# A change to a kernel

A Trainium2 kernel in raw Bass. Each change is traced through the code before it is run; then its result is given, and at the end why.

## The kernel

This version passes the check below. Parts that the changes do not touch are left out, as marked.

~~~python
from contextlib import ExitStack, contextmanager
import concourse.bass as bass
from concourse import mybir
from concourse.alu_op_type import AluOpType as ALU
P = 128
B, N, C = 2, 1024, 128
TOK = B * N
NT = TOK // P
QT_N = N // P
H, DH = 16, 8
SPLIT = 3
KR = SPLIT * SPLIT * DH
E, DFF, TOPK = 8, 512, 2
CAP = -(-5 * TOK * TOPK // (4 * E))
FT = DFF // P
CH = 512
NCH = TOK // CH
TC = CH // P
EPS_LN = 1e-5
EPS_MOE = 1.1920929e-07
SLOTS = CAP // P
# ... lines 22 to 27 stand in the diff
FAR = 1e30
F32 = mybir.dt.float32
BF16 = mybir.dt.bfloat16
U32 = mybir.dt.uint32
ACT = mybir.ActivationFunctionType
AX = mybir.AxisListType.X
SCORE_SCALE = DH ** -0.5
class Chain:
    def __init__(self, eng, sem):
        self.eng, self.sem, self.n = eng, sem, 0
    def __call__(self, ins):
        self.n += 1
        ins.then_inc(self.sem, 1)
        self.eng.wait_ge(self.sem, self.n)
class Phase:
    def __init__(self, nc, tag):
        self.nc, self.tag, self.ctx, self.sems = nc, tag, ExitStack(), []
    def sb(self, name, shape, dt=F32):
        return self.ctx.enter_context(self.nc.sbuf_tensor(f"{self.tag}_{name}", shape, dt))
    def pb(self, name, shape, dt=F32):
        return self.ctx.enter_context(self.nc.psum_tensor(f"{self.tag}_{name}", shape, dt))
    def sem(self, name):
        s = self.nc.alloc_semaphore(f"{self.tag}_{name}")
        self.sems.append(s)
        return s
@contextmanager
def phase(nc, tag):
    ph = Phase(nc, tag)
    yield ph
    nc.clear_and_free_semaphores(ph.sems)
    nc.all_engine_barrier()
    ph.ctx.close()
def spread(ap, shape):
    return ap.to_broadcast(shape)
def layer_norm(nc, tag, src, dst=None, add_to=None):
    with phase(nc, tag) as ph:
        normed = ph.sb("normed", [P, NT, C]) if dst is None else dst
        stats, agg = ph.sb("stats", [P, NT, 6]), ph.sb("agg", [P, NT, 2])
        var, rstd = ph.sb("var", [P, NT]), ph.sb("rstd", [P, NT])
        s_var, s_std, s_own = ph.sem("var"), ph.sem("std"), ph.sem("own")
        with nc.Block() as block:
            @block.vector
            def _(dve):
# ... lines 71 to 77 left out
                nc.vector.tensor_scalar(var[:], agg[:, :, 1], EPS_LN, None, ALU.add).then_inc(s_var, 1)
                dve.wait_ge(s_std, 1)
                own(nc.vector.reciprocal(rstd[:], var[:]))
                for t in range(NT):
                    last = nc.vector.tensor_scalar(normed[:, t, :], src[:, t, :], agg[:, t, 0:1], rstd[:, t:t + 1],
                                                   ALU.subtract, ALU.mult)
                own(last)
                if add_to is not None:
                    own(nc.vector.tensor_tensor(add_to[:], add_to[:], normed[:], ALU.add))
            @block.scalar
            def _(act):
                act.wait_ge(s_var, 1)
                nc.scalar.activation(var[:], var[:], ACT.Sqrt).then_inc(s_std, 1)
def split(nc, own, f, parts):
    for i in range(SPLIT):
# ... lines 93 to 99 stand in the diff
    with phase(nc, tag) as ph:
        xT = ph.sb("xT", [P, 2, P])
        f = ph.sb("f", [P, 2, nf])
        parts = ph.sb("parts", [P, 2, SPLIT, nf], BF16)
        Qx = ph.sb("Qx", [P, 2, H, SPLIT, SPLIT, DH], BF16)
        Kx = ph.sb("Kx", [P, 2, nk, SPLIT, SPLIT, DH], BF16)
        psT = ph.pb("psT", [P, 2, 512])
        psQ = ph.pb("psQ", [P, 2, 512])
        psX = ph.pb("psX", [P, 4, 8, P], BF16)
        (s_t, s_xT, s_qkv, s_pm, s_pre, s_v, s_f, s_split, s_qx, s_kx, s_xq, s_xk, s_eq, s_ek, s_own) = (
            ph.sem(n) for n in "t xT qkv pm pre v f split qx kx xq xk eq ek own".split())
        with nc.Block() as block:
            @block.tensor
            def _(pe):
                def rows(n):
                    s = n % 2
                    if n >= 2:
                        pe.wait_ge(s_pre if pre else s_xT, n - 1)
                    nc.tensor.transpose(psT[:, s, 0:P], xn[:, b * QT_N + n, :], idf[:]).then_inc(s_t, 1)
# ... lines 119 to 121 left out
                    nc.tensor.matmul(psQ[:, s, 0:width], xT[:, s, :], w[:], start=True, stop=True).then_inc(s_qkv, 1)
                    if pre:
                        nc.tensor.matmul(psT[:, s, P:2 * P], pre[0][:], xT[:, s, :], start=True, stop=True).then_inc(s_pm, 1)
# ... lines 125 to 144 left out
            def _(act):
                for n in range(QT_N + 1):
                    s = n % 2
                    if n < QT_N:
                        act.wait_ge(s_t, n + 1)
                        nc.scalar.activation(xT[:, s, :], psT[:, s, 0:P], ACT.Copy).then_inc(s_xT, 1)
                        act.wait_ge(s_f, n + 1)
                        nc.scalar.activation(V[:, n, :, 0:DH], psQ[:, s, wide + kw:width].rearrange("p (g d) -> p g d", d=DH),
                                             ACT.Copy).then_inc(s_v, 1)
                        if pre:
                            act.wait_ge(s_pm, n + 1)
                            nc.scalar.activation(pre[2][:, n * P:(n + 1) * P], psT[:, s, P:2 * P], ACT.Silu,
                                                 bias=pre[1][:, 0:1]).then_inc(s_pre, 1)
                    if n:
                        act.wait_ge(s_xq, n)
                        nc.scalar.activation(QT[0:KR, :, (n - 1) * P:n * P], psX[0:KR, 0:2].rearrange("p a h t -> p (a h) t"),
                                             ACT.Copy).then_inc(s_eq, 1)
            @block.vector
            def _(dve):
                own = Chain(dve, s_own)
                for n in range(QT_N + 1):
# ... lines 166 to 172 stand in the diff
                                                            psQ[:, s, wide:wide + kw], efar[:, j, :], ALU.add))
                        nc.vector.tensor_copy(f[:, s, wide:wide + kw], psQ[:, s, wide:wide + kw]).then_inc(s_f, 1)
                        dve.wait_ge(s_f, n + 1)
                        if n >= 2:
                            dve.wait_ge(s_kx, n - 1)
                        split(nc, own, f[:, s, :], parts[:, s])
                        nc.vector.engine_nop().then_inc(s_split, 1)
                        if n >= 2:
                            dve.wait_ge(s_xq, n - 1)
                        for i in range(SPLIT):
                            last = nc.vector.tensor_copy(
                                Qx[:, s, :, i], spread(parts[:, s, i, 0:wide].rearrange("p (h d) -> p h d", d=DH).unsqueeze(2),
                                                       [P, H, SPLIT, DH]))
                        last.then_inc(s_qx, 1)
                    if n:
                        dve.wait_ge(s_xk, n)
                        nc.vector.tensor_copy(
                            KT[0:KR, :, (n - 1) * P:n * P],
                            psX[0:KR, 2:4].rearrange("p a h t -> p (a h) t")[:, 0:nk, :]).then_inc(s_ek, 1)
# ... lines 192 to 203 left out
def shared_logits(nc, tag, preT, negpi, L):
    with phase(nc, tag) as ph:
        ps = ph.pb("ps", [P, 2, N])
        s_mm, s_even, s_odd = ph.sem("mm"), ph.sem("even"), ph.sem("odd")
        with nc.Block() as block:
            @block.tensor
            def _(pe):
                for t in range(QT_N):
                    if t >= 2:
                        pe.wait_ge(s_odd if t % 2 else s_even, t // 2)
                    for c in range(N // 512):
                        last = nc.tensor.matmul(ps[:, t % 2, c * 512:(c + 1) * 512], preT[:, t * P:(t + 1) * P],
                                                preT[:, c * 512:(c + 1) * 512], start=True, stop=True)
                    last.then_inc(s_mm, 1)
            @block.scalar
            def _(act):
                for t in range(0, QT_N, 2):
                    act.wait_ge(s_mm, t + 1)
                    nc.scalar.activation(L[:, t, :], ps[:, 0, :], ACT.Copy, scale=negpi[:, 0:1]).then_inc(s_even, 1)
            @block.vector
            def _(dve):
                for t in range(1, QT_N, 2):
                    dve.wait_ge(s_mm, t + 1)
                    nc.vector.tensor_scalar(L[:, t, :], ps[:, 1, :], negpi[:, 0:1], None, ALU.mult).then_inc(s_odd, 1)
def attend(nc, tag, b, QT, KT, gkv, V, A, attn, con, segments, rel=None):
    GS = 4
    RPT = H // gkv
    idf, fold = con["idf"], con["fold"]
    with phase(nc, tag) as ph:
        Z = ph.sb("Z", [P, 2, N])
        Pt = ph.sb("Pt", [P, 2, N])
        m = ph.sb("m", [P, 2])
        touch = ph.sb("touch", [P, 3, QT_N])
        touchv = ph.sb("touchv", [P, 1])
        rz = ph.sb("rz", [P, GS])
        Vh = ph.sb("Vh", [P, QT_N, 32])
        Os = ph.sb("Os", [P, 2, GS * P])
        psS = ph.pb("psS", [P, N])
        psT = ph.pb("psT", [P, 2, N // 2])
        psO = ph.pb("psO", [P, 2, GS * P])
        psF = ph.pb("psF", [P, GS, P])
        (s_s, s_z, s_sub, s_t, s_exp, s_pv, s_vh, s_os, s_f, s_rz, s_div, s_clear) = (
            ph.sem(n) for n in "s z sub t exp pv vh os f rz div clear".split())
        if rel:
            EBT, scratch = rel
            rows = ph.sb("rows", [P, 4, BAND])
            psE = ph.pb("psE", [P, BAND])
            s_e, s_rows = ph.sem("e"), ph.sem("rows")
            s_wr = [ph.sem(f"wr{i}") for i in range(4)]
            s_bias = [ph.sem(f"bias{i}") for i in range(QT_N)]
        with nc.Block() as block:
            @block.tensor
            def _(pe):
                def scores(h, qt, u):
                    if not (type(u) is int and u == 0):
                        pe.wait_ge(s_z, u)
                    for var, k0, k1 in segments(qt):
                        kh = h if gkv == H else var * gkv + h // RPT
                        last = nc.tensor.matmul(psS[:, k0:k1], QT[0:KR, h, qt * P:(qt + 1) * P], KT[0:KR, kh, k0:k1],
                                                start=True, stop=True)
                    last.then_inc(s_s, 1)
                def relative(h, qt, v):
                    if not (type(v) is int and v == 0):
                        pe.wait_ge(s_rows, v)
                    nc.tensor.matmul(psE[:], QT[0:KR, h, qt * P:(qt + 1) * P], EBT[0:KR, :], start=True, stop=True).then_inc(s_e, 1)
                def values(h, qt, u, first):
# ... lines 270 to 280 left out
                def to_rows(h, g, first=False):
                    pe.wait_ge(s_os, h * 2 + (g + 1))
                    if not first:
                        pe.wait_ge(s_div, h * 2 + g)
                    for t in range(GS):
                        last = nc.tensor.matmul(psF[:, t, 0:DH + 1], Os[:, g, t * P:(t + 1) * P], fold[:], start=True, stop=True)
                    last.then_inc(s_f, 1)
                def head(h, first=False, final=False):
                    for qt in range(QT_N):
                        u = h * QT_N + qt
                        pe.wait_ge(s_sub, u + 1)
                        for half in range(2):
                            if not (first and qt == 0):
                                pe.wait_ge(s_exp, u * 2 + (half - 1))
                            for k in range(4):
                                kt = half * 4 + k
# ... lines 297 to 324 left out
            def _(dve):
                def copy_out(h, g):
                    dve.wait_ge(s_pv, h * QT_N + (g + 1) * GS)
                    nc.vector.tensor_copy(Os[:, g, :], psO[:, g, :]).then_inc(s_os, 1)
                def divide(h, g):
                    dve.wait_ge(s_f, h * 2 + (g + 1))
                    nc.vector.reciprocal(rz[:], psF[:, :, DH]).then_inc(s_rz, 1)
                    dve.wait_ge(s_rz, h * 2 + (g + 1))
                    nc.vector.tensor_tensor(attn[:, b * QT_N + g * GS:b * QT_N + (g + 1) * GS, bass.ts(h, DH)], psF[:, :, 0:DH],
                                            spread(rz[:].unsqueeze(2), [P, GS, DH]), ALU.mult).then_inc(s_div, 1)
# ... lines 335 to 377 left out
            def _(act):
                def gather(v, slot, reuse):
                    if reuse is not None:
                        act.wait_ge(s_wr[slot], reuse)
                    act.wait_ge(s_e, v + 1)
                    nc.scalar.activation(rows[:, slot, :], psE[:], ACT.Copy).then_inc(s_rows, 1)
# ... lines 384 to 398 left out
            if rel:
                @block.sync
                def _(sp):
                    def store(h, qt):
                        sp.wait_ge(s_rows, h * QT_N + (qt + 1))
                        sp.dma_start(scratch[qt], rows[:, qt % 4, :]).then_inc(s_wr[qt % 4], 16)
                    def fetch(h, qt):
                        sp.wait_ge(s_wr[qt % 4], h * 32 + (16 if qt < 4 else 32))
                        lo, hi = max(qt - 1, 0), min(qt + 2, QT_N)
                        src = scratch[qt]
                        skew = bass.AP(src.tensor, src.offset + 255 - P * (qt - lo), [[BAND - 1, P], [1, (hi - lo) * P]])
                        sp.dma_start(A[:, qt, lo * P:hi * P], skew).then_inc(s_bias[qt], 16)
                    def head(h, first=False):
                        for qt in range(QT_N):
                            store(h, qt)
                            if qt >= 2:
                                fetch(h, qt - 2)
                            elif not first:
                                fetch(h - 1, qt - 2 + QT_N)
                    head(0, first=True)
                    with sp.Fori(1, H) as h:
                        head(h)
                    for qt in (QT_N - 2, QT_N - 1):
# ... lines 422 to 427 stand in the diff
        psT = ph.pb("psT", [P, 2, CH])
        psY = ph.pb("psY", [P, 2, TC, C])
        s_t, s_aT, s_y, s_out, s_own = (ph.sem(n) for n in "t aT y out own".split())
        with nc.Block() as block:
            @block.tensor
            def _(pe):
                for g in range(NCH + 1):
                    if g < NCH:
                        for t in range(TC):
                            last = nc.tensor.transpose(psT[:, g % 2, t * P:(t + 1) * P], attn[:, g * TC + t, :], idf[:])
# ... lines 438 to 447 left out
            def _(act):
                for g in range(NCH):
                    act.wait_ge(s_t, g + 1)
                    if g >= 2:
                        act.wait_ge(s_y, g - 1)
                    nc.scalar.activation(aT[:, g % 2, :], psT[:, g % 2, :], ACT.Copy).then_inc(s_aT, 1)
# ... lines 454 to 465 left out
def to_columns(nc, tag, xn, hT, idf, router=None, logits=None):
    with phase(nc, tag) as ph:
        psT = ph.pb("psT", [P, 2, CH])
        psL = ph.pb("psL", [P, NT, E])
        s_t, s_h, s_l, s_done = (ph.sem(n) for n in "t h l done".split())
# ... lines 471 to 485 left out
            def _(act):
                for g in range(NCH):
                    act.wait_ge(s_t, g + 1)
                    nc.scalar.activation(hT[:, g * CH:(g + 1) * CH], psT[:, g % 2, :], ACT.Copy).then_inc(s_h, 1)
            if router is not None:
                @block.vector
                def _(dve):
                    dve.wait_ge(s_l, 1)
                    nc.vector.tensor_copy(logits[:], psL[:]).then_inc(s_done, 1)
def sparse_experts(nc, tag, logits, xr, y, con, wp, wg, wo, W1, W2, primitives, logit_rows, logit_all, xin, ydr, s_init):
    full = [P, NT, E]
    flat = "p t e -> p (t e)"
    with phase(nc, tag) as ph:
# ... lines 499 to 501 left out
        wide = ph.sb("wide", [P, NT, E, HI])
        col, junk = ph.sb("col", [P, TOK]), ph.sb("junk", [P, TOK])
        ok, thr, cnt, hot, lo, unit, step, tmp = (ph.sb(n, [P, 1]) for n in "ok thr cnt hot lo unit step tmp".split())
# ... lines 505 to 508 left out
        left = ph.sb("left", [P, E])
# ... lines 510 to 524 left out
        psO = ph.pb("psO", [P, 1024])
# ... lines 526 to 530 left out
        (s_own, s_exp, s_arg, s_wide, s_col, s_ok, s_n, s_thr, s_cmp, s_pre, s_kept, s_place) = (
            ph.sem(n) for n in "own exp arg wide col ok n thr cmp pre kept place".split())
# ... lines 533 to 536 left out
        s_t, s_h, s_pg, s_sg, s_ye, s_o, s_oe, s_add = (ph.sem(n) for n in "t h pg sg ye o oe add".split())
        rev, jfac, onehot0, blk, sub, ones, sel16 = (con[n] for n in "rev jfac j blk below ones sel16".split())
        idf, dump, slot0, again = con["idf"], con["dump"], con["slot0"], con["again"]
# ... lines 540 to 544 left out
        with nc.Block() as block:
            @block.sync
            def _(sp):
# ... lines 548 to 552 left out
                def rows(e):
# ... lines 554 to 573 left out
            def _(dve):
# ... lines 575 to 584 left out
                for k in range(TOPK):
                    one = pick[:, k]
# ... lines 587 to 811 left out
def feed_forward(nc, tag, hT, W1, W2, y):
    with phase(nc, tag) as ph:
# ... lines 814 to 816 left out
        s_h, s_g, s_y, s_out = (ph.sem(n) for n in "h g y out".split())
        with nc.Block() as block:
# ... lines 819 to 838 left out
            def _(act):
                for c in range(NCH):
                    if c >= 2:
                        act.wait_ge(s_y, c - 1)
                    for f in range(FT):
                        act.wait_ge(s_h, c * FT + f + 1)
                        nc.scalar.activation(g[:, c % 2, f, :], psH[:, f % 2, :], ACT.Gelu_apprx_tanh).then_inc(s_g, 1)
            @block.vector
            def _(dve):
                for c in range(NCH):
                    dve.wait_ge(s_y, c + 1)
                    nc.vector.tensor_copy(y[:, c * TC:(c + 1) * TC, :], psY[:, c % 2]).then_inc(s_out, 1)
def sandwich(nc: bass.Bass, x, wqkv0, wpre, bpre, wproj, bproj, pi, router, moe_pre, moe_gate, moe_post,
             wqkv1, wo1, far, band, a1, b1, a2, b2, logit_rows, logit_all, con_f, out):
    keep = ExitStack()
    sb = lambda name, shape, dt=F32: keep.enter_context(nc.sbuf_tensor(name, shape, dt))
    scratch = nc.dram_tensor("relative_rows", (QT_N, P, BAND), F32, kind="Internal").ap()
    x_rows = x.rearrange("(t p) c -> p t c", p=P)
    out_rows = out.rearrange("(t p) c -> p t c", p=P)
    X, y, hT = sb("X", [P, NT, C]), sb("y", [P, NT, C]), sb("hT", [P, TOK])
    W1, W2 = sb("W1", [P, DFF]), sb("W2", [P, FT, C])
    idf, idb = sb("idf", [P, P]), sb("idb", [P, P], BF16)
# ... lines 861 to 867 stand in the diff
    xin = nc.dram_tensor("expert_rows", (E * CAP + P, XC), F32, kind="Internal").ap()
    ydr = nc.dram_tensor("token_sums", (TOK + CAP, C), F32, kind="Internal").ap()
    zp = sb("zp", [P, SLOTS, XC])
# ... lines 871 to 877 stand in the diff
                sp.dma_start(X[:], x_rows).then_inc(s_x, 16)
# ... lines 879 to 884 stand in the diff
                n = 0
                for t, val in ((idf, 0.0), (idb, 0.0), (blk, 1.0), (below, 1.0), (ones, 1.0)):
                    g.memset(t[:], val).then_inc(s_id, 1)
                    n += 1
                pool.wait_ge(s_id, n)
                for t in (idf, idb):
                    g.affine_select(out=t[:], in_=t[:], compare_op=ALU.not_equal, fill=1.0, base=0,
                                    pattern=[[-1, P]], channel_multiplier=1).then_inc(s_id, 1)
                    n += 1
                g.affine_select(out=below[:], in_=below[:], compare_op=ALU.is_gt, fill=0.0, base=0,
                                pattern=[[1, P]], channel_multiplier=-1).then_inc(s_id, 1)
                n += 1
                view = blk[:].rearrange("p (a r) -> p a r", r=HI)
                g.affine_select(out=view, in_=view, compare_op=ALU.is_ge, fill=0.0, base=0,
                                pattern=[[-HI, P // HI], [0, HI]], channel_multiplier=1).then_inc(s_id, 1)
                n += 1
                pool.wait_ge(s_id, n)
                g.affine_select(out=view, in_=view, compare_op=ALU.is_gt, fill=0.0, base=HI,
                                pattern=[[HI, P // HI], [0, HI]], channel_multiplier=-1).then_inc(s_id, 1)
                g.memset(zp[:], 0.0).then_inc(s_id, 1)
                pool.wait_ge(s_id, n + 2)
                g.iota(zp[:].bitcast(U32)[:, :, XC - 1], [[1, SLOTS]], base=TOK, channel_multiplier=SLOTS).then_inc(s_id, 1)
                g.memset(again[:], 1.0).then_inc(s_id, 1)
                g.iota(placei[:, 0:1], [[0, 1]], base=E * CAP, channel_multiplier=1).then_inc(s_id, 1)
                g.iota(placei[:, 1:1 + E], [[CAP, E]], base=0, channel_multiplier=0).then_inc(s_id, 1)
                pool.wait_ge(s_id, n + 6)
                g.memset(again[:, :, 0:1], 0.0).then_inc(s_id, 1)
                g.tensor_copy(place[:], placei[:]).then_inc(s_id, 1)
                pool.wait_ge(s_id, n + 8)
    with phase(nc, "a0") as ph:
        xn = ph.sb("xn", [P, NT, C])
# ... lines 916 to 920 left out
            def _(sp):
                for dst, src in ((w, wqkv0), (wp, wpre), (wo, wproj), (bp, bpre), (bo, bproj), (npi, pi)):
                    sp.dma_start(dst[:], src).then_inc(s_in, 16)
                sp.dma_start(xin[0:E * CAP].rearrange("(e p j) c -> p e (j c)", e=E, j=SLOTS),
                             spread(zp[:].rearrange("p j c -> p (j c)").unsqueeze(1), [P, E, SLOTS * XC])).then_inc(s_init, 16)
                sp.dma_start(ydr.rearrange("(a p) c -> p a c", p=P), spread(zp[:, 0:1, 0:C], [P, (TOK + CAP) // P, C])).then_inc(s_init, 16)
                sp.wait_ge(s_in, 96)
            @block.vector
            def _(dve):
                dve.wait_ge(s_in, 96)
                nc.vector.tensor_scalar(npi[:], npi[:], -(C ** -0.5), None, ALU.mult).then_inc(s_pi, 1)
                dve.wait_ge(s_pi, 1)
        layer_norm(nc, "n0", X, dst=xn)
        for b in range(B):
            with phase(nc, f"a0b{b}") as pb_:
                QT, KT = pb_.sb("QT", [P, H, N], BF16), pb_.sb("KT", [P, H, N], BF16)
                V = pb_.sb("V", [P, QT_N, H, DH + 1])
                L = pb_.sb("L", [P, QT_N, N])
                preT = pb_.sb("preT", [P, N])
                s_one = pb_.sem("one")
                with nc.Block() as block:
                    @block.gpsimd
                    def _(pool):
                        nc.gpsimd.memset(V[:, :, :, DH:DH + 1], 1.0).then_inc(s_one, 1)
                        pool.wait_ge(s_one, 1)
# ... lines 946 to 950 left out
    with phase(nc, "e") as ph:
        xr = ph.sb("xr", [P, NT, XC])
        xn = xr[:, :, 0:C]
        logits = ph.sb("logits", [P, NT, E])
        s_ids = ph.sem("ids")
        with nc.Block() as block:
            @block.gpsimd
            def _(pool):
                nc.gpsimd.iota(xr[:].bitcast(U32)[:, :, XC - 1], [[P, NT]], base=0, channel_multiplier=1).then_inc(s_ids, 1)
                pool.wait_ge(s_ids, 1)
        layer_norm(nc, "n1", X, dst=xn)
        to_columns(nc, "c1", xn, hT, idf, router=rt, logits=logits)
# ... lines 963 to 969 stand in the diff
        ef = ph.sb("ef", [P, 2, GKV * DH])
        eb = ph.sb("eb", [P, BAND // P, DH])
        ebp = ph.sb("ebp", [P, SPLIT, BAND // P, DH], BF16)
        ebx = ph.sb("ebx", [P, BAND // P, SPLIT, SPLIT, DH], BF16)
        EBT = ph.sb("EBT", [P, BAND], BF16)
        with phase(nc, "band") as pw:
            psB = pw.pb("psB", [P, BAND // P, P], BF16)
            s_in, s_own, s_x, s_t = (pw.sem(n) for n in "in own x t".split())
            with nc.Block() as block:
                @block.sync
                def _(sp):
                    for dst, src in ((eb[:], band.rearrange("(t p) d -> p t d", p=P)), (w[:], wqkv1), (wo[:], wo1),
                                     (ef[:], far.rearrange("p (a k) -> p a k", a=2))):
                        sp.dma_start(dst, src).then_inc(s_in, 16)
                    sp.wait_ge(s_in, 64)
                @block.vector
                def _(dve):
                    own = Chain(dve, s_own)
                    dve.wait_ge(s_in, 64)
                    split(nc, own, eb[:], ebp)
                    for j in range(SPLIT):
                        last = nc.vector.tensor_copy(ebx[:, :, :, j], spread(ebp[:, j].unsqueeze(2), [P, BAND // P, SPLIT, DH]))
                    last.then_inc(s_x, 1)
                    dve.wait_ge(s_t, 1)
                    own(nc.vector.tensor_copy(EBT[0:KR, :], psB[0:KR].rearrange("p t k -> p (t k)")))
                @block.tensor
                def _(pe):
                    pe.wait_ge(s_x, 1)
                    for t in range(BAND // P):
                        last = nc.tensor.transpose(psB[0:KR, t, :], ebx[:, t].rearrange("p i j d -> p (i j d)"), idb[:])
                    last.then_inc(s_t, 1)
        layer_norm(nc, "n2", X, dst=xn)
        def segments(qt):
            cuts = [0, max(qt - 1, 0) * P, min(qt + 2, QT_N) * P, N]
            found = []
            for var, k0, k1 in ((1, cuts[0], cuts[1]), (0, cuts[1], cuts[2]), (2, cuts[2], cuts[3])):
                for a, z in ((k0, min(k1, 512)), (max(k0, 512), k1)):
                    if a < z:
                        found.append((var, a, z))
            return found
        for b in range(B):
# ... lines 1011 to 1029 stand in the diff
        xn = ph.sb("xn", [P, NT, C])
        layer_norm(nc, "n3", X, dst=xn)
        to_columns(nc, "c3", xn, hT, idf)
        feed_forward(nc, "g3", hT, W1, W2, y)
        layer_norm(nc, "m3", y, add_to=X)
    with phase(nc, "store") as ph:
        s_out = ph.sem("out")
        with nc.Block() as block:
            @block.sync
            def _(sp):
                sp.dma_start(out_rows, X[:]).then_inc(s_out, 16)
                sp.wait_ge(s_out, 16)
    keep.close()
def kernel(**inputs):
# ... lines 1044 to 1048 left out
    rel = a["L1_attn_E"]
    last = rel.shape[0] - 1
    band = rel[np.clip(255 - np.arange(BAND), -(last // 2), last // 2) + last // 2]
    groups = a["L1_attn_Wk"].shape[0] // heads
    far = np.concatenate([np.tile(rel[last], groups), np.tile(rel[0], groups)])
# ... lines 1054 to 1085 left out
    for name, v in ins.items():
        v = np.ascontiguousarray(v)
        arrays[f"in_{name}"] = v
        args.append(nc.dram_tensor(f"in_{name}", v.shape, mybir.dt.from_np(v.dtype), kind="ExternalInput").ap())
    args.append(nc.dram_tensor("out_x", (TOK, C), F32, kind="ExternalOutput").ap())
# ... lines 1091 to 1093 left out
~~~

## The check

Each version is built for the chip and then run in the instruction-level simulator with its race detector on. The run must end, and the outputs must be finite and agree with the reference within bounds. A version can fail by a data race, a semaphore race, a deadlock, NaN or inf, wrong values, a read of memory that it has not written, or a refusal by the build. The simulator fills memory that was never written with NaN and refuses most reads of bytes that still belong to an earlier tile.

## Change 1, to the kernel above

~~~diff
--- before.py
+++ after.py
@@ -22,6 +22,7 @@
 HALF = CAP // 2
 XC = C + E + 1
 BAND = 512
+GKV = 4
 RANK_ROWS = 32 * 64
 KT_C = RANK_ROWS // P
 HI = 16
@@ -93,7 +94,7 @@
         own(nc.vector.tensor_copy(parts[:, i], f))
         if i < SPLIT - 1:
             own(nc.vector.tensor_tensor(f, f, parts[:, i], ALU.subtract))
-def project(nc, tag, b, xn, w, gkv, QT, KT, V, idf, idb, pre=None, efar=None):
+def project(nc, tag, b, xn, w, gkv, QT, KT, V, idf, idb, pre=None, efar=None, scale=-SCORE_SCALE):
     nvar = 3 if efar is not None else 1
     wide, kw = H * DH, gkv * DH
     nf, nk, width = wide + nvar * kw, nvar * gkv, wide + 2 * kw
@@ -166,7 +167,7 @@
                     s = n % 2
                     if n < QT_N:
                         dve.wait_ge(s_qkv, n + 1)
-                        own(nc.vector.tensor_scalar(f[:, s, 0:wide], psQ[:, s, 0:wide], -SCORE_SCALE, None, ALU.mult))
+                        own(nc.vector.tensor_scalar(f[:, s, 0:wide], psQ[:, s, 0:wide], scale, None, ALU.mult))
                         if efar is not None:
                             for j in range(2):
                                 own(nc.vector.tensor_tensor(f[:, s, wide + (j + 1) * kw:wide + (j + 2) * kw],
@@ -422,6 +423,301 @@
                         fetch(H - 1, qt)
                     for qt in range(QT_N):
                         sp.wait_ge(s_bias[qt], 16 * H)
+def attend_direct(nc, tag, b, QT, KT, V, attn, con, segments, EBT, scratch):
+    GROUPS, J, GRP = (H // 4) * QT_N, 4, 4
+    TILES = GROUPS * J
+    W, BW, KM = DH + 1, 3 * P, KR + SPLIT
+    ZR, AR, MR, PR, RR = 3, 8, 4, 4, 3
+    idf, idb, fold = con["idf"], con["idb"], con["fold4"]
+    lo = lambda qt: max(qt - 1, 0) * P
+    hi = lambda qt: min(qt + 2, QT_N) * P
+    band = lambda qt: [kt for kt in range(QT_N) if lo(qt) <= kt * P < hi(qt)]
+    off = lambda qt: [kt for kt in range(QT_N) if kt not in band(qt)]
+    order = lambda qt: band(qt) + off(qt)
+    def item(G, i):
+        return G * 9 + (i if i < 4 else i + 1)
+    def extra(G):
+        return (G - 1) * 9 + 4 if G else -1
+    with phase(nc, tag) as ph:
+        rows = ph.sb("rows", [P, 4, BAND])
+        A = ph.sb("A", [P, AR, BW])
+        Zb = ph.sb("Zb", [P, ZR, J, BW])
+        mm = ph.sb("mm", [P, AR, 4])
+        m = ph.sb("m", [P, ZR, J])
+        left = ph.sb("left", [P, ZR, J])
+        mp = ph.sb("mp", [P, ZR, SPLIT, J], BF16)
+        mr = ph.sb("mr", [P, 2, P], BF16)
+        Pt = ph.sb("Pt", [P, PR, J * P])
+        Vh = ph.sb("Vh", [P, QT_N, GKV, 32])
+        Os = ph.sb("Os", [P, GRP * P])
+        rz = ph.sb("rz", [P, GRP, J])
+        touch = ph.sb("touch", [P, 2, AR])
+        psS = ph.pb("psS", [P, 3, 512])
+        psE = ph.pb("psE", [P, BAND])
+        psT = ph.pb("psT", [P, RR, J * P])
+        psO = ph.pb("psO", [P, GRP * P])
+        (s_e, s_rows, s_s, s_h, s_m, s_sub, s_mp, s_mt, s_me, s_u, s_exp, s_pv, s_os, s_f, s_rz, s_div, s_clear, s_vh, s_small) = (
+            ph.sem(n) for n in "e rows s h m sub mp mt me u exp pv os f rz div clear vh small".split())
+        s_wr = [ph.sem(f"wr{i}") for i in range(4)]
+        s_bias = [ph.sem(f"bias{i}") for i in range(AR)]
+        s_md = [ph.sem("md0"), ph.sem("md1")]
+        s_one = ph.sem("one")
+        with nc.Block() as block:
+            @block.tensor
+            def _(pe):
+                def relative(G, j):
+                    u, hq, qt = G * J + j, G // QT_N, G % QT_N
+                    if u:
+                        pe.wait_ge(s_rows, u)
+                    nc.tensor.matmul(psE[:], QT[0:KR, hq * J + j, qt * P:(qt + 1) * P], EBT[0:KR, :], start=True, stop=True).then_inc(s_e, 1)
+                def scores(G, j, c):
+                    v, hq, qt = (G * J + j) * 2 + c, G // QT_N, G % QT_N
+                    if v >= 3:
+                        pe.wait_ge(s_h, v - 2)
+                    for var, k0, k1 in segments(qt):
+                        if c * 512 <= k0 < (c + 1) * 512:
+                            last = nc.tensor.matmul(psS[:, v % 3, k0 - c * 512:k1 - c * 512], QT[0:KR, hq * J + j, qt * P:(qt + 1) * P],
+                                                    KT[0:KR, var * GKV + hq, k0:k1], start=True, stop=True)
+                    last.then_inc(s_s, 1)
+                def ring_free(n):
+                    if n < RR - 1:
+                        return
+                    if n == RR - 1:
+                        pe.wait_ge(s_me, 1)
+                        return
+                    before = n - RR
+                    G, pos = before // 9, before % 9
+                    if pos == 4:
+                        if G + 1 < GROUPS:
+                            pe.wait_ge(s_me, G + 2)
+                        if G % 4 == 1 and G > 4:
+                            pe.wait_ge(s_div, G // 4)
+                    else:
+                        pe.wait_ge(s_exp, G * 8 + (pos if pos < 4 else pos - 1) + 1)
+                def unit(G, i):
+                    hq, qt = G // QT_N, G % QT_N
+                    kt = order(qt)[i]
+                    n = item(G, i)
+                    out = psT[:, n % RR, :]
+                    ring_free(n)
+                    if kt in band(qt):
+                        if i == 0:
+                            pe.wait_ge(s_sub, (G + 1) * J)
+                        for j in range(J):
+                            last = nc.tensor.transpose(out[:, j * P:(j + 1) * P], Zb[:, G % ZR, j, kt * P - lo(qt):(kt + 1) * P - lo(qt)], idf[:])
+                    else:
+                        if kt == off(qt)[0]:
+                            pe.wait_ge(s_md[G % 2], 48 * (G // 2 + 1))
+                        var = 1 if kt * P < lo(qt) else 2
+                        last = nc.tensor.matmul(out, KT[0:KM, var * GKV + hq, kt * P:(kt + 1) * P],
+                                                QT[0:KM, hq * J:(hq + 1) * J, qt * P:(qt + 1) * P], start=True, stop=True)
+                    last.then_inc(s_u, 1)
+                def values(G, i):
+                    hq, qt = G // QT_N, G % QT_N
+                    q = G * 8 + i
+                    if q == 0:
+                        pe.wait_ge(s_vh, GKV)
+                    if i == 0 and G and G % GRP == 0:
+                        pe.wait_ge(s_os, G // GRP)
+                    pe.wait_ge(s_exp, q + 1)
+                    for j in range(J):
+                        last = nc.tensor.matmul(psO[32 * j:32 * j + 32, (qt % GRP) * P:(qt % GRP + 1) * P], Vh[:, order(qt)[i], hq, :],
+                                                Pt[:, q % PR, j * P:(j + 1) * P], start=i == 0, stop=i == QT_N - 1)
+                    last.then_inc(s_pv, 1)
+                def turn_max(G, n):
+                    pe.wait_ge(s_mp, G + 1)
+                    nc.tensor.transpose(psT[0:SPLIT * J, n % RR, 0:P // 2].bitcast(BF16), mp[:, G % ZR].rearrange("p s j -> p (s j)"), idb[:]).then_inc(s_mt, 1)
+                def to_rows(c, n):
+                    pe.wait_ge(s_os, c + 1)
+                    for t in range(GRP):
+                        last = nc.tensor.matmul(psT[:, n % RR, 256 + t * 64:256 + t * 64 + J * W], Os[:, t * P:(t + 1) * P], fold[:], start=True, stop=True)
+                    last.then_inc(s_f, 1)
+                for G in range(-3, GROUPS):
+                    for i in range(QT_N):
+                        if G >= 0:
+                            unit(G, i)
+                        if i < 2:
+                            if G >= 1:
+                                values(G - 1, i + 6)
+                        elif i == 2:
+                            if G >= 0 and (G == 0 or G % GRP):
+                                values(G, 0)
+                        elif i == 3:
+                            if G >= 0:
+                                if G and G % GRP == 0:
+                                    values(G, 0)
+                                values(G, 1)
+                        elif G >= 0:
+                            values(G, i - 2)
+                        if 0 <= G + 2 < GROUPS:
+                            scores(G + 2, i // 2, i % 2)
+                        if i % 2 and G + 3 < GROUPS:
+                            relative(G + 3, i // 2)
+                        if i == 3 and G >= 0:
+                            n = G * 9 + 4
+                            ring_free(n)
+                            if G + 1 < GROUPS:
+                                turn_max(G + 1, n)
+                            if G % 4 == 1 and G > 4:
+                                to_rows(G // 4 - 1, n)
+                    if G == -1:
+                        turn_max(0, extra(0))
+                for i in (6, 7):
+                    values(GROUPS - 1, i)
+                n = GROUPS * 9
+                ring_free(n)
+                to_rows(GROUPS // GRP - 1, n)
+            @block.vector
+            def _(dve):
+                v = nc.vector
+                def tile(G, j):
+                    u, qt = G * J + j, G % QT_N
+                    l, h = lo(qt), hi(qt)
+                    col = 0
+                    for c in range(2):
+                        dve.wait_ge(s_s, 2 * u + c + 1)
+                        ps = psS[:, (2 * u + c) % 3, :]
+                        k0, k1 = max(l, c * 512), min(h, (c + 1) * 512)
+                        a0, a1 = (c * 512, k0) if k0 < k1 and k0 > c * 512 else (k1, (c + 1) * 512) if k0 < k1 else (c * 512, (c + 1) * 512)
+                        ends = [(a0, a1)]
+                        if k0 < k1 and k0 > c * 512 and k1 < (c + 1) * 512:
+                            ends.append((k1, (c + 1) * 512))
+                        for a0, a1 in ends:
+                            if a0 < a1:
+                                last = v.reduce_max(mm[:, u % AR, col:col + 1], ps[:, a0 - c * 512:a1 - c * 512], AX)
+                                col += 1
+                        if k0 < k1:
+                            if k0 == l:
+                                dve.wait_ge(s_bias[u % AR], 16 * (u // AR + 1))
+                                v.memset(touch[:, 0, u % AR:u % AR + 1], 0.0)
+                                if G >= ZR and j == 0:
+                                    dve.wait_ge(s_u, (G - ZR) * 8 + len(band(G % QT_N - ZR + (QT_N if G % QT_N < ZR else 0))))
+                                    v.memset(touch[:, 1, u % AR:u % AR + 1], 0.0)
+                            last = v.tensor_tensor_reduce(out=Zb[:, G % ZR, j, k0 - l:k1 - l], in0=ps[:, k0 - c * 512:k1 - c * 512],
+                                                          in1=A[:, u % AR, k0 - l:k1 - l], scale=1.0, scalar=-3e38,
+                                                          op0=ALU.add, op1=ALU.max, accum_out=mm[:, u % AR, col:col + 1])
+                            col += 1
+                        last.then_inc(s_h, 1)
+                def max_rows(G):
+                    dve.wait_ge(s_mt, G + 1)
+                    if G >= 2:
+                        dve.wait_ge(s_md[G % 2], 48 * (G // 2))
+                    n = extra(G)
+                    v.tensor_copy(mr[0:SPLIT * J, G % 2, :], psT[0:SPLIT * J, n % RR, 0:P // 2].bitcast(BF16)).then_inc(s_me, 1)
+                def copy_out(c):
+                    dve.wait_ge(s_pv, (c + 1) * GRP * 8)
+                    if c:
+                        dve.wait_ge(s_f, c)
+                    v.tensor_copy(Os[:], psO[:]).then_inc(s_os, 1)
+                def divide(c, n):
+                    dve.wait_ge(s_f, c + 1)
+                    got = psT[:, n % RR, 256:512].rearrange("p (t k) -> p t k", t=GRP)[:, :, 0:J * W].rearrange("p t (j d) -> p t j d", d=W)
+                    v.reciprocal(rz[:], got[:, :, :, DH]).then_inc(s_rz, 1)
+                    dve.wait_ge(s_rz, c + 1)
+                    hq, o = c // 2, c % 2
+                    out = attn[:, b * QT_N + o * GRP:b * QT_N + (o + 1) * GRP, hq * J * DH:(hq + 1) * J * DH]
+                    v.tensor_tensor(out.rearrange("p t (j d) -> p t j d", d=DH), got[:, :, :, 0:DH],
+                                    spread(rz[:].unsqueeze(3), [P, GRP, J, DH]), ALU.mult).then_inc(s_div, 1)
+                def group_max(G):
+                    dve.wait_ge(s_h, (G + 1) * J * 2)
+                    if G >= ZR:
+                        dve.wait_ge(s_mp, G - ZR + 1)
+                    u = G * J % AR
+                    v.reduce_max(m[:, G % ZR, :], mm[:, u:u + J, 0:4 if G % QT_N in (3, 4) else 3], AX).then_inc(s_m, 1)
+                for G in range(-2, GROUPS):
+                    for j in range(J):
+                        if G + 2 < GROUPS:
+                            tile(G + 2, j)
+                            if j == J - 1:
+                                group_max(G + 2)
+                        if j == 0 and G > 0 and G % GRP == 0:
+                            copy_out(G // GRP - 1)
+                        if j == 2:
+                            if 0 <= G and G + 1 < GROUPS:
+                                max_rows(G + 1)
+                            if G % 4 == 1 and G > 4:
+                                divide(G // 4 - 1, G * 9 + 4)
+                    if G == -1:
+                        max_rows(0)
+                copy_out(GROUPS // GRP - 1)
+                divide(GROUPS // GRP - 1, GROUPS * 9)
+            @block.gpsimd
+            def _(pool):
+                g = nc.gpsimd
+                own = Chain(pool, s_small)
+                g.memset(Vh[:], 0.0).then_inc(s_clear, 1)
+                pool.wait_ge(s_clear, 1)
+                for k in range(GKV):
+                    g.tensor_copy(Vh[:, :, k, 0:W], V[:, :, k, :]).then_inc(s_vh, 1)
+                for G in range(GROUPS):
+                    qt, z = G % QT_N, G % ZR
+                    pool.wait_ge(s_m, G + 1)
+                    if G >= ZR:
+                        pool.wait_ge(s_mt, G - ZR + 1)
+                    for j in range(J):
+                        zb = Zb[:, z, j, 0:hi(qt) - lo(qt)]
+                        g.tensor_scalar(zb, zb, m[:, z, j:j + 1], None, ALU.subtract).then_inc(s_sub, 1)
+                    own(g.tensor_scalar(left[:, z, :], m[:, z, :], -1.0, None, ALU.mult))
+                    for i in range(SPLIT):
+                        if i < SPLIT - 1:
+                            own(g.tensor_copy(mp[:, z, i, :], left[:, z, :]))
+                            own(g.tensor_tensor(left[:, z, :], left[:, z, :], mp[:, z, i, :], ALU.subtract))
+                        else:
+                            g.tensor_copy(mp[:, z, i, :], left[:, z, :]).then_inc(s_mp, 1)
+            @block.scalar
+            def _(act):
+                def gather(G, j):
+                    u = G * J + j
+                    act.wait_ge(s_e, u + 1)
+                    if u >= 4:
+                        act.wait_ge(s_wr[u % 4], 16 * (u // 4))
+                    nc.scalar.activation(rows[:, u % 4, :], psE[:], ACT.Copy).then_inc(s_rows, 1)
+                for G in range(-3, GROUPS):
+                    for i in range(QT_N):
+                        if G >= 0:
+                            q = G * 8 + i
+                            act.wait_ge(s_u, q + 1)
+                            if q >= PR:
+                                act.wait_ge(s_pv, q - PR + 1)
+                            nc.scalar.activation(Pt[:, q % PR, :], psT[:, item(G, i) % RR, :], ACT.Exp).then_inc(s_exp, 1)
+                        if i % 2 and G + 3 < GROUPS:
+                            gather(G + 3, i // 2)
+            @block.sync
+            def _(sp):
+                sp.dma_start(KT[KR:KM, :, :].rearrange("p a n -> p (a n)").rearrange("p (r n) -> p r n", n=P),
+                             spread(con["ones"][0:SPLIT, :].unsqueeze(1), [SPLIT, 3 * GKV * QT_N, P])).then_inc(s_one, 16)
+                sp.wait_ge(s_one, 16)
+                def store(u):
+                    sp.wait_ge(s_rows, u + 1)
+                    if u >= QT_N:
+                        sp.wait_ge(s_bias[u % AR], 16 * (u // AR))
+                    sp.dma_start(scratch[u % QT_N], rows[:, u % 4, :]).then_inc(s_wr[u % 4], 16)
+                def fetch(u):
+                    qt = (u // J) % QT_N
+                    sp.wait_ge(s_wr[u % 4], 16 * (u // 4 + 1))
+                    if u >= AR:
+                        sp.wait_ge(s_h, 2 * (u - AR) + 2)
+                    src = scratch[u % QT_N]
+                    skew = bass.AP(src.tensor, src.offset + 255 - P * (qt - lo(qt) // P), [[BAND - 1, P], [1, hi(qt) - lo(qt)]])
+                    sp.dma_start(A[:, u % AR, 0:hi(qt) - lo(qt)], skew).then_inc(s_bias[u % AR], 16)
+                def max_rows(G):
+                    hq, qt = G // QT_N, G % QT_N
+                    sp.wait_ge(s_me, G + 1)
+                    for s in range(SPLIT):
+                        sp.dma_start(QT[KR + s:KR + s + 1, hq * J:(hq + 1) * J, qt * P:(qt + 1) * P], mr[s * J:(s + 1) * J, G % 2, :]).then_inc(s_md[G % 2], 16)
+                for G in range(-3, GROUPS):
+                    for j in range(J):
+                        u = (G + 3) * J + j
+                        if u < TILES:
+                            store(u)
+                        if 2 <= u < TILES + 2:
+                            fetch(u - 2)
+                        if j == 3 and 0 <= G + 1 < GROUPS:
+                            max_rows(G + 1)
+                for i in range(AR):
+                    sp.wait_ge(s_bias[i], 16 * (TILES // AR))
+                for i in range(2):
+                    sp.wait_ge(s_md[i], 48 * (GROUPS // 2))
 def output_projection(nc, tag, attn, w, y, idf, residual=None, bias=None):
     with phase(nc, tag) as ph:
         aT = ph.sb("aT", [P, 2, CH])
@@ -861,7 +1157,8 @@
     blk, below, ones = sb("blk", [P, P]), sb("below", [P, P], BF16), sb("ones", [P, P], BF16)
     cf = sb("cf", [P, 3 + E + E + DH + 1])
     place, placei, again = sb("place", [P, 1 + E]), sb("placei", [P, 1 + E], U32), sb("again", [P, E, NT])
-    con = {"idf": idf, "blk": blk, "below": below, "ones": ones, "j": cf[:, 0:1], "jfac": cf[:, 1:3],
+    fold4 = sb("fold4", [P, 4 * (DH + 1)])
+    con = {"idf": idf, "fold4": fold4, "idb": idb, "blk": blk, "below": below, "ones": ones, "j": cf[:, 0:1], "jfac": cf[:, 1:3],
            "rev": cf[:, 3:3 + E], "sel16": cf[:, 3 + E:3 + 2 * E],
            "fold": cf[:, 3 + 2 * E:3 + 2 * E + DH + 1],
            "dump": place[:, 0:1], "slot0": place[:, 1:1 + E], "again": again}
@@ -871,7 +1168,7 @@
     rt = sb("rt", [P, E])
     s_init = nc.alloc_semaphore("init")
     with phase(nc, "load") as ph:
-        s_x, s_c, s_id = ph.sem("x"), ph.sem("c"), ph.sem("id")
+        s_x, s_c, s_id, s_fold = ph.sem("x"), ph.sem("c"), ph.sem("id"), ph.sem("fold")
         with nc.Block() as block:
             @block.sync
             def _(sp):
@@ -879,6 +1176,15 @@
                 sp.dma_start(cf[:], con_f).then_inc(s_x, 16)
                 sp.dma_start(rt[:], router).then_inc(s_x, 16)
                 sp.wait_ge(s_x, 48)
+            @block.vector
+            def _(dve):
+                v = nc.vector
+                v.memset(fold4[:], 0.0).then_inc(s_fold, 1)
+                dve.wait_ge(s_fold, 1)
+                dve.wait_ge(s_x, 48)
+                for j in range(4):
+                    v.tensor_copy(fold4[32 * j:32 * j + 32, j * (DH + 1):(j + 1) * (DH + 1)], con["fold"][32 * j:32 * j + 32, :]).then_inc(s_fold, 1)
+                dve.wait_ge(s_fold, 5)
             @block.gpsimd
             def _(pool):
                 g = nc.gpsimd
@@ -963,7 +1269,6 @@
         sparse_experts(nc, "x1", logits, xr, y, con, moe_pre, moe_gate, moe_post, W1, W2, (a1, b1, a2, b2), logit_rows, logit_all,
                        xin, ydr, s_init)
         layer_norm(nc, "m1", y, add_to=X)
-    GKV = far.shape[1] // (2 * DH)
     with phase(nc, "a1") as ph:
         xn = hT[:].rearrange("p (t c) -> p t c", c=C)
         w, wo = ph.sb("w", [P, wqkv1.shape[1]]), ph.sb("wo", [P, C])
@@ -1011,19 +1316,14 @@
             with phase(nc, f"a1b{b}") as pb_:
                 QT, KT = pb_.sb("QT", [P, H, N], BF16), pb_.sb("KT", [P, 3 * GKV, N], BF16)
                 V = pb_.sb("V", [P, QT_N, GKV, DH + 1])
-                A = pb_.sb("A", [P, QT_N, N])
-                s_one, s_zero = pb_.sem("one"), pb_.sem("zero")
+                s_one = pb_.sem("one")
                 with nc.Block() as block:
                     @block.gpsimd
                     def _(pool):
                         nc.gpsimd.memset(V[:, :, :, DH:DH + 1], 1.0).then_inc(s_one, 1)
                         pool.wait_ge(s_one, 1)
-                    @block.vector
-                    def _(dve):
-                        nc.vector.memset(A[:], 0.0).then_inc(s_zero, 1)
-                        dve.wait_ge(s_zero, 1)
-                project(nc, f"p1{b}", b, xn, w, GKV, QT, KT, V, idf, idb, efar=ef)
-                attend(nc, f"t1{b}", b, QT, KT, GKV, V, A, y, con, segments, rel=(EBT, scratch))
+                project(nc, f"p1{b}", b, xn, w, GKV, QT, KT, V, idf, idb, efar=ef, scale=SCORE_SCALE)
+                attend_direct(nc, f"t1{b}", b, QT, KT, V, y, con, segments, EBT, scratch)
         output_projection(nc, "o1", y, wo, y, idf)
         layer_norm(nc, "m2", y, add_to=X)
     with phase(nc, "f") as ph:
~~~

### Trace

1. Hunks in order.
 - A global `GKV = 4` replaces the local computed one.
 - `project` gains `scale`; the f tile uses it.
 - `attend_direct` is new. PSUM: psS 3 banks, psE 1, psT 3, psO 1. It adds SBUF rings rows/A/Zb/mm/m/left/mp/mr/Pt, about 34 semaphores, and work on all five engines.
 - `fold4` is new and built in "load" by DVE; `con` gains fold4 and idb.
 - Block a1 drops the [P,8,1024] A and its memset, and calls project with `SCORE_SCALE`, then attend_direct.

2. Space. PSUM is 3+1+3+1 = 8 banks, exactly full. SBUF: the removed A was 32 KiB plus the old Z and Pt at 8 KiB each. The new A is 8·384·4 = 12 KiB, Zb 18 KiB, rows 8, Pt 8, Vh 4. No growth of concern.

3. fold4. DVE clears it, waits s_fold 1 and s_x 48 (cf landed), copies strips at partitions 0/32/64/96, and waits s_fold 5. `con["fold"]` is a view of cf. The pieces are 32 rows by 9 columns, and later use lies behind the phase end.

4. Sign. Only layer 1 passes the positive scale. Scores, relative rows and far terms all carry Q, so they flip together. Layer 0 keeps the default. Removing the A memset is safe: fetch writes exactly `0:hi-lo` and DVE reads `k0-l:k1-l`, inside that.

5. Relative ring. GROUPS = 32, TILES = 128. `relative` u waits s_rows u. `gather` u>=4 waits s_wr[u%4] at 16(u//4). `store` u>=8 waits s_bias[u%8] at 16(u//8), so fetch(u-8) has left scratch. `fetch` u>=8 waits s_h 2(u-8)+2, so tile u-8 has left A. Each DMA semaphore has one transfer in flight at a time. Skew offset for qt>=1 is 127, and 127+383 = 510 stays inside a 512 row.

6. Do mm columns match the reduce? qt=0: off (256,512), band, off (512,1024), giving 3. qt=2: (0,128), band, (512,1024), 3. qt=3: (0,256), band, (640,1024), band, 4. qt=4: also 4. qt=5: (0,512), (896,1024), band, 3. qt=7: (0,512), (512,768), band, 3. `0:4 if G % QT_N in (3, 4) else 3` reads only written columns. `group_max` waits s_h (G+1)*8, which closes the read-after-write on DVE.

7. psS. Chunk v waits s_h v-2, the release of v-3, which is the same bank. Zb: tile(G,0) for G>=3 waits s_u (G-3)*8+len(band). Band units come first in `order`, so all transposes of the old slot are done, and the index expression equals (G-3)%8. m: group_max waits s_mp G-2. mp: pool waits s_mt G-2. left: its last reader increments s_mp, covered through s_m. Each pool instruction stays in its own partitions, and the small chain waits through `own`.

8. Max rows. `turn_max` gives [12,128] bf16 in 64 fp32 columns. DVE copies it to mr[:,G%2] after s_md[G%2] reaches 48(G//2): at G=2 that is 48, so G=0's three DMAs are done. SP sends rows s*4..s*4+3 to QT row 72+s. PE waits 48(G//2+1) before the first off unit. KT rows 72..74 get ones by a DMA that SP waits for first. Source is [4,128], destination [1,4,128]: equal element counts, extra unit axis; whether the builder demands equal ranks is not shown. The sum -max in three bf16 parts times 1 is sound.

9. psT ring, slot n%3. n=2 waits s_me 1, since extra(0) = -1 sits in slot 2. n=3 waits s_exp 1. n=7 has before=4, waiting s_me 2. n=52 (G=5,i=6) has before=49, waiting s_me 7 and s_div 1. Final n=288 has before=285, pos 6, waiting s_exp 254. In G=31 slot 283 is unused, and ring_free(283) already covered 280.

10. Does one bank hold two users? At G=5 PE issues `turn_max(6,49)` into columns 0:64, then `to_rows(0,49)` into 256 onward of the same bank. DVE `max_rows(6)` waits only s_mt 7. The PSUM page of the Trainium skill says a TensorE write and a VectorE read in one bank and quadrant collide even at different columns, so this looks like a collision.

11. The DVE program decides it. max_rows(G+1) is issued at j==2, after `tile(G + 2, j)`. tile(7,2) waits s_s for scores(7,2,0) and (7,2,1), which PE issues at i=4 and i=5, after to_rows at i=3. The TensorE page states that matmuls complete in program order, so to_rows is finished before max_rows reads. The last case, G=29, still has tile(31,2). The suspicion of step 10 is therefore wrong. `divide` waits s_f, and the next bank user waits s_div.

12. Deadlock at that spot. unit(0,6) needs s_me 2. DVE gets there after tile(2,2), needing scores at i=4,5 (earlier on PE) and fetch(10). SP reaches that after store(12), which needs relative(3,0) at i=1. ACT gather(3,0) follows exp 1. All earlier. Startup: tile(0,2) needs fetch(2) after store(4), from relative(1,0) at G=-2, i=1; scores v=3 needs only s_h 1. SP max_rows(0) follows fetch(9), waiting s_h 4, which is met. No cycle.

13. psO. values(G,0) at i=2 or 3 comes after values(G-1,7) at i=1, so the start clear meets no open group in that quadrant. At G=4 PE waits s_os 1; copy_out(0) waits s_pv 32, reached at i=1, and tile(6,0) before it needs i=0,1 only. Os rewrite waits s_f c. Vh is cleared then filled; PE waits s_vh 4. Pt slot waits s_pv q-3. Zero-padded Vh columns keep all of Os finite. fold4 then yields columns j*9+d, which divide reads as (j d), with sum at DH; hq=c//2 and o=c%2 match G.

14. Ends. SP waits s_bias at 16·16 and s_md at 768, equal to 48·16. Matmul rows 0:75 are all written before off units. tensor_tensor_reduce has one PSUM input and one SBUF input, which is legal.

15. Weighing. No ordering fault survives. The riskiest access is DVE's read of the psT extra slot beside to_rows, closed by `dve.wait_ge(s_s, 2 * u + c + 1)` in tile(G+2,2). Residual doubts are the DMA rank difference and the fixed GKV, whose input shape is not printed. A pass is expected.

Verdict before the run: it passes the check (chance of passing: 80 in 100).

### Result

The version passed the check. It also gave the right result on a Trainium2 chip.

## Why change 1 passed

A near version produced NaN or inf:

~~~text
NonfiniteError: t10_psT has 6 nan elements, 0.390625%
~~~

From that version to this one:

~~~diff
--- before.py
+++ after.py
@@ -481,5 +481,8 @@
                     last.then_inc(s_s, 1)
                 def ring_free(n):
-                    if n < RR:
+                    if n < RR - 1:
+                        return
+                    if n == RR - 1:
+                        pe.wait_ge(s_me, 1)
                         return
                     before = n - RR
@@ -559,5 +562,5 @@
                                 to_rows(G // 4 - 1, n)
                     if G == -1:
-                        turn_max(0, 0)
+                        turn_max(0, extra(0))
                 for i in (6, 7):
                     values(GROUPS - 1, i)
@@ -600,5 +603,5 @@
                     if G >= 2:
                         dve.wait_ge(s_md[G % 2], 48 * (G // 2))
-                    n = extra(G) if G else 0
+                    n = extra(G)
                     v.tensor_copy(mr[0:SPLIT * J, G % 2, :], psT[0:SPLIT * J, n % RR, 0:P // 2].bitcast(BF16)).then_inc(s_me, 1)
                 def copy_out(c):
~~~

The easiest place to break is the first use of the psT ring by the max rows. `turn_max(0, extra(0))` puts twelve bf16 rows in a psT bank, and DVE copies them out later in `max_rows(0)`. In Python `-1 % 3` is 2, so they sit in slot 2. `unit(0, 0)` and `unit(0, 1)` fill slots 0 and 1. Item 2 is the first to need slot 2, and `if n == RR - 1: pe.wait_ge(s_me, 1)` holds it until DVE's copy has incremented `s_me`.

The near version used slot 0 for both sides and returned at once for `n < RR`. `unit(0, 0)` writes slot 0 straight after `turn_max(0, 0)`. Its only wait, `s_sub` at 4, is met before Pool raises `s_mp`, on which turn_max waited. Nothing made PE wait for the copy.

The message fits that read: `mr[0:SPLIT * J, ...]` takes 12 × 128 = 1536 bf16 elements, and 6 of 1536 is 0.390625%. Likely the copy saw fp32 words from the transposes through its bf16 view, some of which decode as NaN.

The ordering rule comes from the code. By the PSUM page, the unordered TensorE write and VectorE read could also collide on the chip; the near version's chip behaviour is not run.

The trace in hindsight. Step 9 decided it: "n=2 waits s_me 1, since extra(0) = -1 sits in slot 2" is the guard the near version lacked, though step 15 ranked another access as riskiest. Steps 10 and 11 handle the shared bank correctly: scores(7,2) follows `to_rows` on PE. Step 10's "waits only s_mt 7" leaves out the wait on `s_md[0]` at 144, which does not order the read behind `to_rows` either.

Step 5 is false as worded: "Each DMA semaphore has one transfer in flight at a time". `s_md[G%2]` takes three DMAs together, as step 8 says. It is harmless because every wait asks for the full 48.

The pass settles the two doubts left open: the `[4,128]` to `[1,4,128]` DMA is accepted, and the fixed `GKV = 4` fits the test input. Beyond that GKV shape, step 13 also rested on the contents of `con["fold"]`, which no printed line shows.

To carry over. When a PSUM ring also carries an extra item written before the loop starts, work out its slot and check that the first ring item in that slot waits for the extra item's reader, since the early items that skip the ring wait may have no other protection.
